# A change to a kernel

A Trainium2 kernel in raw Bass. Each change is traced through the code before it is run; then its result is given, and at the end why.

## The inputs

The reference program's inputs, by name, type and shape:

~~~text
x: float32 [50000, 128]
src: int32 [50000]
dst: int32 [50000]
L0_gnn_coeffs_t: float32 [3]
L0_gnn_lin_weight: float32 [3, 128, 128]
L0_gnn_lin_bias: float32 [3, 128]
L0_gnn_att_src: float32 [3, 1, 4, 32]
L0_gnn_att_dst: float32 [3, 1, 4, 32]
L1_gnn_W1: float32 [256, 128]
L1_gnn_b1: float32 [128]
L1_gnn_W2: float32 [128, 1]
L1_gnn_b2: float32 [1]
L1_gnn_Wl: float32 [128, 128]
L1_gnn_bl: float32 [128]
~~~

## The kernel

This version passes the check below. Parts that the changes do not touch are left out, as marked.

~~~python
import concourse.bass as bass
from concourse import mybir
from contextlib import ExitStack
F32 = mybir.dt.float32
I32 = mybir.dt.int32
ALU = mybir.AluOpType
ACT = mybir.ActivationFunctionType
AX = mybir.AxisListType
P = 128
N = 50000
E = 50000
D = 128
# ... lines 13 to 18 left out
EC = 14
T = 2 * EC * -(-E // (P * 2 * EC))
ECHUNKS = T // EC
SLOTS = EC + 1
# ... lines 23 to 26 left out
NC = 10
# ... lines 28 to 31 left out
NGROUP = 3
NGROUPS = -(-NC // NGROUP)
assert ECHUNKS % 2 == 0 and NGROUPS == 4
assert 0 < T - NCHUNKS * NC <= NGROUP
assert ((NCHUNKS - 2) // NB * NB + 2 + NB) * NC <= T + 2 * EC
# ... lines 37 to 39 left out
AGG = D + 2
RADIX = max(P, T)
def wait_past(eng, sem, value):
    if isinstance(value, int) and value <= 0:
        return
    eng.wait_ge(sem, value)
# ... lines 46 to 83 left out
class Mem:
    def __init__(self, nc, ctx):
        self.nc, self.ctx = nc, ctx
    def sb(self, name, shape, dt=F32):
        return self.ctx.enter_context(self.nc.sbuf_tensor(name, shape, dt))
    def ps(self, name, banks=1):
        return self.ctx.enter_context(self.nc.psum_tensor(name, [P, 512 * banks], F32))
# ... lines 91 to 94 left out
class Const:
    def __init__(self, m):
        self.ident = m.sb("ident", [P, P])
        self.ones = m.sb("ones", [P, P])
        self.before = m.sb("before", [P, P])
# ... lines 100 to 103 left out
        self.w1_dst = m.sb("w1_dst", [P, D])
        self.b1 = m.sb("b1", [P, D])
        self.w2 = m.sb("w2", [P, D])
        self.b2 = m.sb("b2", [P, 1])
# ... lines 108 to 126 left out
def constants(nc, m, k, coeffs, lin_weight, lin_bias, att_src, att_dst, w1, b1, w2, b2, wl, bl):
# ... lines 128 to 134 left out
    ps_w = m.ps("ps_w")
    ps_b = m.ps("ps_b")
# ... lines 137 to 139 left out
    with nc.Block() as block:
        @block.sync
        def _(sp):
            loads = [
# ... lines 144 to 147 left out
                (mix[:, :], coeffs.unsqueeze(0).to_broadcast([P, SLICES])),
                (k.w1_src[:, :], w1[0:D, :]),
                (k.w1_dst[:, :], w1[D:2 * D, :]),
                (k.b1[:, :], b1.unsqueeze(0).to_broadcast([P, D])),
                (k.w2[:, :], w2.rearrange("d one -> one d").to_broadcast([P, D])),
                (k.b2[:, :], b2.unsqueeze(0).to_broadcast([P, 1])),
                (k.wl[:, :], wl[:, :]),
                (k.bl[:, :], bl.unsqueeze(0).to_broadcast([P, D])),
# ... lines 156 to 162 left out
        def _(pool):
            wait_apart(pool, k.pool_past, filled, 1)
            nc.gpsimd.affine_select(out=k.ident[:, :], in_=k.ones[:, :], pattern=[[-1, P]], compare_op=ALU.is_equal,
# ... lines 166 to 174 left out
        def _(v):
# ... lines 176 to 194 left out
            v.tensor_copy(eye_att[:, 0:D], k.ident[:, :])
# ... lines 196 to 205 left out
def edges_in(nc, m, k, e, src, dst, flag):
# ... lines 207 to 210 left out
    ps_f = m.ps("ps_fall")
    blank, loaded, step, counted = m.sem("edges_blank"), m.sem("edges_loaded"), m.sem("falls_step"), m.sem("falls_counted")
    with nc.Block() as block:
        @block.sync
        def _(sp):
            wait_apart(sp, k.sp_past, blank, 1)
            loads = [
                (e.src[0:P - 1, 0:T], src[0:LAST_FULL].rearrange("(p t) -> p t", t=T)),
                (e.src[P - 1:P, 0:REST], src[LAST_FULL:E].unsqueeze(0)),
                (e.dst[0:P - 1, :], dst[0:LAST_FULL].rearrange("(p t) -> p t", t=T)),
                (e.dst[P - 1:P, 0:REST], dst[LAST_FULL:E].unsqueeze(0)),
                (prev[0:1, 1:T], dst[0:T - 1].unsqueeze(0)),
                (prev[1:P - 1, :], dst[T - 1:LAST_FULL - 1].rearrange("(p t) -> p t", t=T)),
                (prev[P - 1:P, 0:REST + 1], dst[LAST_FULL - 1:E].unsqueeze(0)),
# ... lines 225 to 247 left out
def edges_sorted(nc, m, k, e, flag, by_low, by_dst):
# ... lines 249 to 260 left out
    ps_c = m.ps("ps_count")
    ps_e = m.ps("ps_before")
# ... lines 263 to 344 left out
def k_ones(k, n):
    return k.ones[:, 0:1].to_broadcast([P, n])
# ... lines 347 to 390 left out
        ins = v.bn_stats(stats[0:parts, j, :], x(j))
# ... lines 392 to 403 left out
def nodes_in(nc, m, k, e, x, by_src, by_dst, pairs):
# ... lines 405 to 409 left out
    turned = [m.sb(f"turned{i}", [P, NGROUP, P]) for i in range(2)]
# ... lines 411 to 414 left out
    ps_t = [m.ps(f"ps_t{i}") for i in range(2)]
    ps_a = [m.ps(f"ps_a{i}") for i in range(2)]
    ps_b = [m.ps(f"ps_b{i}") for i in range(2)]
    ps_e = m.ps("ps_e")
    ps_s = m.ps("ps_s")
# ... lines 420 to 424 left out
    norm_done, turn_done, turn_kept, mul_done, mul_kept = (
# ... lines 426 to 436 left out
    with nc.Block() as block:
# ... lines 438 to 467 left out
        def _(v):
# ... lines 469 to 509 left out
            def keep(ch, g):
# ... lines 511 to 513 left out
                v.tensor_tensor(src_rows[ch.buf][0:p, j:j + n, :], ps_a[b][0:p, 0:n * XT].rearrange("p (j f) -> p j f", j=n),
                                k.proj_bias[0:p, 0:XT].unsqueeze(1).to_broadcast([p, n, XT]), op=ALU.add)
                v.tensor_tensor(pair_rows[ch.buf][0:p, j:j + n, D:PAIR],
                                ps_b[b][0:p, 0:n * D].rearrange("p (j f) -> p j f", j=n),
                                k.b1[0:p, :].unsqueeze(1).to_broadcast([p, n, D]), op=ALU.add).then_inc(mul_kept, 1)
            def keep_scores(ch):
# ... lines 520 to 522 left out
                v.tensor_tensor(e_scores[:, 0:cols, :], ps_s[:, 0:cols * HEADS].rearrange("p (j f) -> p j f", j=cols),
                                small[ch.buf][:, 6, NC:NC + cols].unsqueeze(2).to_broadcast([P, cols, HEADS]),
                                op=ALU.mult).then_inc(e_read, 1)
                v.wait_ge(e_read, ch.c + 1)
                v.tensor_tensor(dst_rows[ch.buf][:, 0:cols, D:XD], e_scores[:, 0:cols, :],
                                k.proj_bias[:, XT:XT + HEADS].unsqueeze(1).to_broadcast([P, cols, HEADS]),
                                op=ALU.add).then_inc(e_kept, 1)
            def body(now, _1, soon):
                if soon:
                    statistics(soon)
                for g in range(NGROUPS):
                    if now and g < now.groups():
                        keep(now, g)
# ... lines 536 to 543 left out
        def _(act):
            def turn(ch, g):
# ... lines 546 to 549 left out
                act.activation(turned[b][:, 0:n, 0:p], ps_t[b][:, 0:n * D].rearrange("p (j f) -> p j f", j=n)[:, :, 0:p],
                               ACT.Copy).then_inc(turn_kept, 1)
# ... lines 552 to 556 left out
            def norm(ch, g):
                p, s = ch.parts, small[ch.buf]
                q, b, j0, n = ch.group(g)
                for j in range(j0, j0 + n):
                    act.activation(src_rows[ch.buf][0:p, j, 0:D], pair_rows[ch.buf][0:p, j, 0:D], ACT.Relu,
                                   bias=s[0:p, 7, j:j + 1], scale=s[0:p, 6, j:j + 1])
                j0, n = edge_group(ch, g)
                for j in range(j0, j0 + n):
                    ins = act.activation(centred[ch.buf][:, j, :], dst_rows[ch.buf][:, j, 0:D], ACT.Relu,
                                         bias=s[:, 8, NC + j:NC + j + 1])
                ins.then_inc(norm_done, 1)
            def body(now, next_, soon):
# ... lines 569 to 571 left out
                for g in range(NGROUPS):
# ... lines 573 to 576 left out
                    if soon and g == 1:
                        act.wait_ge(varied, soon.c + 1)
                        for p, t in sections(soon):
                            ins = act.activation(small[soon.buf][0:p, 5, t], small[soon.buf][0:p, 4, t], ACT.Sqrt,
                                                 bias=k.eps[0:p, :])
# ... lines 582 to 584 left out
        def _(pe):
            def turn_over(ch, g):
# ... lines 587 to 589 left out
                wait_past(pe, turn_kept, q - 1)
                for i in range(n):
                    ins = pe.transpose(ps_t[b][:, i * D:i * D + p], src_rows[ch.buf][0:p, j + i, 0:D], k.ident[0:p, 0:p])
# ... lines 593 to 595 left out
                for i in range(n):
                    ins = pe.transpose(ps_e[:, i * D:(i + 1) * D], centred[ch.buf][:, j + i, :], k.ident[:, :])
                ins.then_inc(e_turn_done, 1)
            def multiply(ch, g):
                p = ch.parts
                q, b, j, n = ch.group(g)
                pe.wait_ge(turn_kept, q + 1)
                wait_past(pe, mul_kept, q - 1)
                for i in range(n):
                    pe.matmul(ps_a[b][0:p, i * XT:(i + 1) * XT], turned[b][:, i, 0:p], k.proj[:, 0:XT], start=True, stop=True)
                    ins = pe.matmul(ps_b[b][0:p, i * D:(i + 1) * D], turned[b][:, i, 0:p], k.w1_src[:, :], start=True, stop=True)
# ... lines 607 to 626 left out
def attention(nc, m, k, e, by_src, by_dst, pairs, h_rev, sums, joint):
    HALF = EC // 2
# ... lines 629 to 635 left out
    score_in = m.sb("score_in", [P, HEADS, SLOTS])
    reset_in = m.sb("reset_in", [P, HEADS, SLOTS])
    peak = m.sb("peak", [P, HEADS, SLOTS])
    gap = m.sb("gap", [P, 2, HEADS, EC])
    fade = m.sb("fade", [P, HEADS, SLOTS])
    weight = m.sb("weight", [P, HEADS, SLOTS])
    total = m.sb("total", [P, HEADS, SLOTS])
    over = m.sb("over", [P, HEADS, EC])
    fades = m.sb("fades", [P, D, SLOTS])
    part = m.sb("part", [P, D, SLOTS])
    acc = m.sb("acc", [P, D, SLOTS])
# ... lines 647 to 653 left out
    turned = [m.sb(f"at_turned{i}", [P, HALF, P]) for i in range(2)]
    zeros = m.sb("zeros", [P, EC * AGG])
    ps_t = [m.ps(f"at_ps_t{i}", 2) for i in range(2)]
    ps_p = [m.ps(f"at_ps_p{i}", 2) for i in range(2)]
# ... lines 658 to 661 left out
    zeroed, ready, set_up = m.sem("at_zeroed"), m.sem("at_indices"), m.sem("at_set_up")
# ... lines 663 to 665 left out
    norm_done, turn_done, turn_kept, mul_done, rows_done, scanned = (
# ... lines 667 to 671 left out
    with nc.Block() as block:
# ... lines 673 to 698 left out
        def _(sp):
            wait_apart(sp, k.sp_past, set_up, 1)
# ... lines 701 to 718 left out
        def _(v):
# ... lines 720 to 729 left out
            v.memset(zeros[:, :], 0.0).then_inc(set_up, 1)
            v.wait_ge(set_up, 1)
            def chunk(c, b, turn):
# ... lines 733 to 739 left out
                v.tensor_copy(score_in[:, :, 0:1], peak[:, :, EC:SLOTS])
                v.tensor_copy(weight[:, :, 0:1], total[:, :, EC:SLOTS])
                v.tensor_copy(part[:, :, 0:1], acc[:, :, EC:SLOTS])
                v.tensor_copy(reset_in[:, :, 1:SLOTS], e.reset[:, cols].unsqueeze(1).to_broadcast([P, HEADS, EC])).then_inc(step, 1)
# ... lines 744 to 748 left out
                v.scalar_tensor_tensor(out=score_in[:, :, 1:SLOTS], in0=score[:, :, :], scalar=SLOPE, in1=score[:, :, :],
# ... lines 750 to 755 left out
                v.tensor_tensor(score[:, :, :], peak[:, :, 0:EC], reset_in[:, :, 1:SLOTS], op=ALU.add).then_inc(step, 1)
                v.tensor_tensor(gap[:, 1, :, :], score_in[:, :, 1:SLOTS], peak[:, :, 1:SLOTS], op=ALU.subtract)
                at(4)
                v.tensor_tensor(gap[:, 0, :, :], score[:, :, :], peak[:, :, 1:SLOTS], op=ALU.subtract).then_inc(gaps, 1)
# ... lines 760 to 763 left out
                v.tensor_tensor(part[:, :, 1:SLOTS].rearrange("p (h f) j -> p h f j", h=HEADS),
                                xs[:, :, 0:D].rearrange("p j (h f) -> p h f j", h=HEADS),
                                weight[:, :, 1:SLOTS].unsqueeze(2).to_broadcast([P, HEADS, CH, EC]),
                                op=ALU.mult).then_inc(step, 1)
                v.wait_ge(scanned, 3 * c + 2)
                v.tensor_scalar(over[:, :, :], total[:, :, 1:SLOTS], 1e-16, None, op0=ALU.add).then_inc(step, 1)
# ... lines 770 to 776 left out
                v.tensor_tensor(mixed[:, :, :].rearrange("p j (h f) -> p h f j", h=HEADS),
                                acc[:, :, 1:SLOTS].rearrange("p (h f) j -> p h f j", h=HEADS),
                                score[:, :, :].unsqueeze(2).to_broadcast([P, HEADS, CH, EC]),
# ... lines 780 to 800 left out
                v.tensor_tensor(caught[:, :, :], acc[:, :, 1:SLOTS], mark.unsqueeze(1).to_broadcast([P, D, EC]), op=ALU.mult)
                v.tensor_tensor(few[:, 0, :, :], peak[:, :, 1:SLOTS], mark.unsqueeze(1).to_broadcast([P, HEADS, EC]), op=ALU.mult)
                v.tensor_tensor(few[:, 1, :, :], total[:, :, 1:SLOTS], mark.unsqueeze(1).to_broadcast([P, HEADS, EC]),
# ... lines 804 to 812 left out
                for half in range(2):
                    js = slice(half * HALF, half * HALF + HALF)
                    v.wait_ge(mul_done, 2 * c + half + 1)
                    v.tensor_tensor(out[:, js, D:PAIR], ps_p[half][:, 0:HALF * D].rearrange("p (j f) -> p j f", j=HALF),
                                    k.b1[:, :].unsqueeze(1).to_broadcast([P, HALF, D]), op=ALU.add).then_inc(rows_done, 1)
# ... lines 818 to 820 left out
            v.tensor_copy(joint["tail"][:, D + HEADS:D + 2 * HEADS], total[:, :, EC]).then_inc(set_up, 1)
            v.wait_ge(set_up, 2)
        @block.scalar
        def _(act):
            def chunk(c, b, turn):
                act.wait_ge(gaps, c + 1)
                act.activation(fade[:, :, 1:SLOTS], gap[:, 0, :, :], ACT.Exp).then_inc(fade_done, 1)
                act.activation(weight[:, :, 1:SLOTS], gap[:, 1, :, :], ACT.Exp).then_inc(weight_done, 1)
                act.wait_ge(fade_done, c + 1)
                act.activation(fades[:, :, :].rearrange("p (h f) j -> p h f j", h=HEADS),
                               fade[:, :, :].unsqueeze(2).to_broadcast([P, HEADS, CH, SLOTS]), ACT.Copy).then_inc(spread, 1)
                act.wait_ge(varied, c + 1)
                act.activation(small[:, 5, :], small[:, 4, :], ACT.Sqrt, bias=k.eps[:, :]).then_inc(rooted, 1)
# ... lines 834 to 837 left out
                for half in range(2):
                    for j in range(half * HALF, (half + 1) * HALF):
                        ins = act.activation(h_rows[b][:, EC - 1 - j, :], out_rows[b][:, j, 0:D], ACT.Relu,
                                             bias=small[:, 7, j:j + 1], scale=small[:, 6, j:j + 1])
                    ins.then_inc(norm_done, 1)
                for half in range(2):
                    act.wait_ge(turn_done, 2 * c + half + 1)
                    wait_past(act, mul_done, 2 * c + half - 1)
                    act.activation(turned[half][:, :, :], ps_t[half][:, 0:HALF * P].rearrange("p (j f) -> p j f", j=HALF),
                                   ACT.Copy).then_inc(turn_kept, 1)
            edge_chunks(act, chunk)
        @block.tensor
        def _(pe):
            def chunk(c, b, turn):
                for half in range(2):
                    pe.wait_ge(norm_done, 2 * c + half + 1)
                    wait_past(pe, turn_kept, 2 * c + half - 1)
                    for i in range(HALF):
                        ins = pe.transpose(ps_t[half][:, i * P:(i + 1) * P], h_rows[b][:, EC - 1 - (half * HALF + i), :], k.ident[:, :])
                    ins.then_inc(turn_done, 1)
                for half in range(2):
                    pe.wait_ge(turn_kept, 2 * c + half + 1)
                    wait_past(pe, rows_done, 2 * c + half - 1)
                    for i in range(HALF):
                        ins = pe.matmul(ps_p[half][:, i * D:(i + 1) * D], turned[half][:, i, :], k.w1_src[:, :], start=True, stop=True)
                    ins.then_inc(mul_done, 1)
            edge_chunks(pe, chunk)
def joints(nc, m, k, e, x, pairs, h_rev, joint):
# ... lines 866 to 869 left out
    same = [m.sb(f"j_same{i}", [P, 2, P]) for i in range(2)]
# ... lines 871 to 887 left out
    ps_k = m.ps("j_ps_k")
    ps_m = m.ps("j_ps_m", 2)
    ps_s = m.ps("j_ps_s", 1)
    ps_h = m.ps("j_ps_h")
    step, turned, peaks, weighed, gathered, out, stage, muls, acts = (
# ... lines 893 to 895 left out
    keyed, indexed, masked, summed, normed_, h_kept, ready = (
# ... lines 897 to 899 left out
    with nc.Block() as block:
        @block.vector
        def _(v):
# ... lines 903 to 918 left out
            v.wait_ge(turned, 1)
            keys = ps_k[:, 0:2 * P].rearrange("p (a f) -> p a f", a=2)
            for i in range(2):
                link(v.tensor_scalar(same[i][:, :, :], keys, key[:, i:i + 1], None, op0=ALU.is_equal))
            v.sem_inc(masked, 1)
            for i in range(2):
                link(v.tensor_scalar(pen[:, :, :], same[i][:, :, :], -1.0, BIG, op0=ALU.add, op1=ALU.mult))
                v.wait_ge(peaks, 1)
                link(v.tensor_tensor(cand[:, :, :], ps_m[:, :].rearrange("p (h a) -> p h a", h=HEADS),
                                     pen[:, :, :].rearrange("p a f -> p (a f)").unsqueeze(1).to_broadcast([P, HEADS, 2 * P]), op=ALU.add))
# ... lines 929 to 932 left out
            for i in range(2):
                v.tensor_tensor(scaled[:, i, 0:D].rearrange("p (h f) -> p h f", h=HEADS),
                                part[i][:, 0:D].rearrange("p (h f) -> p h f", h=HEADS),
                                fac[:, i, :].unsqueeze(2).to_broadcast([P, HEADS, CH]), op=ALU.mult)
                link(v.tensor_tensor(scaled[:, i, D:W], part[i][:, D + HEADS:D + 2 * HEADS], fac[:, i, :], op=ALU.mult))
            v.sem_inc(stage, 1)
            v.tensor_tensor(scrap[:, :], same[0][:, 0, :], k.upto[:, :], op=ALU.mult)
            link(v.tensor_reduce(cnt[:, 1:2], same[1][:, 0, :], AX.X, ALU.max))
# ... lines 941 to 955 left out
            for i in range(2):
# ... lines 957 to 959 left out
                link(v.tensor_tensor(rows[i][:, 0:D].rearrange("p (h f) -> p h f", h=HEADS),
                                     got[:, 0:D].rearrange("p (h f) -> p h f", h=HEADS),
                                     fac[:, i, :].unsqueeze(2).to_broadcast([P, HEADS, CH]), op=ALU.mult))
                link(v.tensor_tensor(rows[i][:, 0:D], rows[i][:, 0:D], xrow[i][:, 0:D], op=ALU.add))
            norm_stats(v, lambda j: rows[j][:, 0:D], stats, P, range(2)).then_inc(normed_, 1)
            norm_moments(v, stats, small, normed_, 0, P, 2)
            link(v.scalar_tensor_tensor(out=small[:, 4, :], in0=small[:, 3, :], scalar=0.25, in1=small[:, 2, :],
                                        op0=ALU.mult, op1=ALU.add))
            v.sem_inc(stage, 1)
            v.wait_ge(acts, 1)
            link(v.reciprocal(small[:, 6, :], small[:, 5, :]))
            link(v.scalar_tensor_tensor(out=small[:, 7, :], in0=small[:, 0, :], scalar=-0.5, in1=small[:, 6, :],
                                        op0=ALU.mult, op1=ALU.mult))
            v.sem_inc(stage, 1)
            v.wait_ge(muls, 2)
            for i in range(2):
                link(v.tensor_copy(hT[i][:, :], ps_h[:, i * P:(i + 1) * P]))
            v.sem_inc(stage, 1)
            v.wait_ge(muls, 4)
            for i in range(2):
                link(v.tensor_tensor(rows[i][:, D:PAIR], ps_h[:, 256 + i * D:256 + (i + 1) * D], k.b1[:, :], op=ALU.add))
            v.sem_inc(ready, 1)
        @block.scalar
        def _(act):
            act.wait_ge(stage, 1)
            act.activation(fac[:, :, :], fac[:, :, :], ACT.Exp).then_inc(weighed, 1)
            act.wait_ge(stage, 3)
            act.activation(small[:, 5, :], small[:, 4, :], ACT.Sqrt, bias=k.eps[:, :]).then_inc(acts, 1)
            act.wait_ge(stage, 4)
            for i in range(2):
                act.activation(h[i][:, :], rows[i][:, 0:D], ACT.Relu, bias=small[:, 7, i:i + 1],
                               scale=small[:, 6, i:i + 1]).then_inc(h_kept, 1)
        @block.tensor
        def _(pe):
            pe.wait_ge(keyed, 1)
            for i in range(2):
                ins = pe.transpose(ps_k[:, i * P:(i + 1) * P], key[:, i:i + 1].to_broadcast([P, P]), k.ident[:, :])
            ins.then_inc(turned, 1)
            for hd in range(HEADS):
                for i in range(2):
                    ins = pe.transpose(ps_m[:, (2 * hd + i) * P:(2 * hd + i + 1) * P],
                                       part[i][:, D + hd:D + hd + 1].to_broadcast([P, P]), k.ident[:, :])
            ins.then_inc(peaks, 1)
            pe.wait_ge(masked, 1)
            pe.wait_ge(stage, 2)
            for i in range(2):
                for j in range(2):
                    ins = pe.matmul(ps_s[:, i * W:(i + 1) * W], same[j][:, i, :], scaled[:, j, :], start=(j == 0), stop=(j == 1))
            ins.then_inc(summed, 1)
            for i in range(2):
                pe.wait_ge(h_kept, 2)
                pe.transpose(ps_h[:, i * P:(i + 1) * P], h[i][:, :], k.ident[:, :]).then_inc(muls, 1)
            pe.wait_ge(stage, 5)
            for i in range(2):
                pe.matmul(ps_h[:, 256 + i * D:256 + (i + 1) * D], hT[i][:, :], k.w1_src[:, :], start=True, stop=True).then_inc(muls, 1)
        @block.gpsimd
        def _(pool):
            wait_apart(pool, k.pool_past, indexed, 1)
            for i in range(2):
                pool.indirect_dma_start(xrow[i][:, :], None, x[:, :],
                                        bass.IndirectOffsetOnAxis(key_at[i][:, 0:1], 0)).then_inc(gathered, 16)
            wait_apart(pool, k.pool_past, ready, 1)
            for i in range(2):
                pool.indirect_dma_start(pairs[:, :], bass.IndirectOffsetOnAxis(put[i][:, 0:1], 0), rows[i][:, :], None,
                                        bounds_check=N - 1, oob_is_err=False).then_inc(out, 16)
            pool.indirect_dma_start(h_rev.rearrange("p t f -> (p t) f"), bass.IndirectOffsetOnAxis(h_put[:, 0:1], 0),
                                    h[1][:, :], None, bounds_check=P * T - 1, oob_is_err=False).then_inc(out, 16)
            wait_apart(pool, k.pool_past, out, 48)
        @block.sync
        def _(sp):
            wait_apart(sp, k.sp_past, h_kept, 2)
            sp.dma_start(h_rev[:, 0:1, :].rearrange("p one f -> p (one f)"), h[0][:, :]).then_inc(tails_out, 16)
            wait_apart(sp, k.sp_past, tails_out, 16)
def messages(nc, m, k, e, halves, h_rev, sums):
    TG = 4
    tgroups = [(j, min(TG, EC - j)) for j in range(0, EC, TG)]
    NT = len(tgroups)
    VG = 3
    vgroups = [(j, min(VG, EC - j)) for j in range(0, EC, VG)]
    NV = len(vgroups)
    h_in = [m.sb(f"me_h{i}", [P, EC, D]) for i in range(2)]
    prod = [m.sb(f"me_prod{i}", [P, EC, D]) for i in range(2)]
    out = [m.sb(f"me_out{i}", [P, EC, AGG]) for i in range(2)]
    at_in = [m.sb(f"me_at{i}", [P, EC], I32) for i in range(2)]
# ... lines 1044 to 1050 stand in the diff
    cnt = [m.sb(f"me_cnt{i}", [P, EC]) for i in range(2)]
    once = m.sb("me_once", [P, EC])
    less = m.sb("me_less", [P, EC])
# ... lines 1054 to 1064 stand in the diff
    ready, set_up, ends_in, keep_in, scanned = (m.sem("me_indices"), m.sem("me_set_up"), m.sem("me_ends_in"),
                                                m.sem("me_keep_in"), m.sem("me_scanned"))
    turn_done, turn_kept, q_done, q_kept, r_done, r_kept = (m.sem("me_turn_done"), m.sem("me_turn_kept"), m.sem("me_q_done"),
                                                            m.sem("me_q_kept"), m.sem("me_r_done"), m.sem("me_r_kept"))
    step, dotted, masked, msg_done, to_done, v_done, v_kept, free = (
        m.sem("me_step"), m.sem("me_dotted"), m.sem("me_masked"), m.sem("me_msg_done"), m.sem("me_to_done"),
        m.sem("me_v_done"), m.sem("me_v_kept"), m.sem("me_out_free"))
    STEPS = 3 + NT
    PER = EC // 2
    assert NT % 2 == 0
    def chunks_but_last(eng, body):
        body(0, 0, 0)
        body(1, 1, 0)
        with eng.Fori(1, ECHUNKS // 2 - 1) as k:
            body(2 * k, 0, k)
            body(2 * k + 1, 1, k)
        body(ECHUNKS - 2, 0, ECHUNKS // 2 - 1)
        body(ECHUNKS - 1, 1, ECHUNKS // 2 - 1, after=False)
    with nc.Block() as block:
        @block.gpsimd
        def _(pool):
            def pick(b, j):
                pool.indirect_dma_start(prod[b][:, j, :], None, halves[:, :],
                                        bass.IndirectOffsetOnAxis(at_in[b][:, j:j + 1], 0)).then_inc(picked[b], 16)
            def add(c, b, j):
                wait_apart(pool, k.pool_past, added[j % 2], 16 * (PER * c + j // 2))
                pool.indirect_dma_start(sums[j % 2][:, :], bass.IndirectOffsetOnAxis(at_out[b][:, j:j + 1], 0),
                                        out[b][:, j, :], None, compute_op=ALU.add).then_inc(added[j % 2], 16)
            def chunk(c, b, ahead=True):
                if ahead:
                    wait_apart(pool, k.pool_past, ready, c + 3)
                    pick(b, 0)
                wait_apart(pool, k.pool_past, v_kept, NV * c + NV)
                wait_apart(pool, k.pool_past, to_done, c + 1)
                for j in range(EC):
                    add(c, b, j)
                    if ahead and j + 1 < EC:
                        pick(b, j + 1)
            for b in range(2):
                wait_apart(pool, k.pool_past, ready, b + 1)
                for j in range(EC):
                    pick(b, j)
            chunk(0, 0)
            chunk(1, 1)
            with pool.Fori(1, ECHUNKS // 2 - 1) as t:
                chunk(2 * t, 0)
                chunk(2 * t + 1, 1)
            chunk(ECHUNKS - 2, 0, ahead=False)
            chunk(ECHUNKS - 1, 1, ahead=False)
            for b in range(2):
                wait_apart(pool, k.pool_past, added[b], 16 * PER * ECHUNKS)
        @block.sync
        def _(sp):
            def chunk(c, b, turn):
                wait_apart(sp, k.sp_past, ends_in, c - 1)
                sp.dma_start(h_in[b][:, :, :], h_rev[:, bass.ds(c * EC, EC), :]).then_inc(landed[b], 16)
            edge_chunks(sp, chunk)
        @block.vector
        def _(v):
            def indices(c, b):
                v.tensor_copy(keys[b][:, :], e.key_rev[:, bass.ds(c * EC, EC)])
                v.tensor_copy(at_in[b][:, :], e.pick_rev[:, bass.ds(c * EC, EC)]).then_inc(ready, 1)
            def match(c, b):
                for g, (j0, n) in enumerate(tgroups):
                    v.wait_ge(r_done, NT * c + g + 1)
                    if g == 0:
# ... lines 1131 to 1137 stand in the diff
            for b in range(2):
                indices(b, b)
            v.memset(keep[:, :, 0:1], 0.0)
            v.memset(xn[1][:, :, :], 0.0)
            v.memset(msg[:, :, D + 1:AGG], 1.0).then_inc(set_up, 1)
            v.wait_ge(set_up, 1)
            match(0, 0)
            def chunk(c, b, turn, after=True):
                base = c * STEPS
                def at(n):
                    v.wait_ge(step, base + n)
                wait_past(v, scanned, c)
                v.wait_ge(ends_in, c + 1)
# ... lines 1151 to 1157 stand in the diff
                v.tensor_scalar(once[:, :], cnt[b][:, :], 1.0, None, op0=ALU.is_equal)
                v.tensor_scalar(less[:, :], keys[b][:, :], k.trash[:, :], None, op0=ALU.subtract).then_inc(step, 1)
                at(2)
                v.tensor_tensor(to_f[:, :], once[:, :], less[:, :], op=ALU.mult).then_inc(step, 1)
                if after:
                    match(c + 1, 1 - b)
                at(3)
                if not (isinstance(c, int) and c < 2):
                    for table in range(2):
                        v.wait_ge(added[table], 16 * PER * (c - 1))
                v.tensor_scalar(at_out[b][:, :], to_f[:, :], k.trash[:, :], None, op0=ALU.add).then_inc(to_done, 1)
                v.wait_ge(picked[b], 16 * EC * (turn + 1))
                z = prod[b]
# ... lines 1171 to 1177 stand in the diff
                                           in1=k.w2[:, :].unsqueeze(1).to_broadcast([P, n, D]), op0=ALU.max,
                                           op1=ALU.mult).then_inc(step, 1)
                at(3 + NT)
                v.tensor_reduce(logit[:, :], z[:, :, :], AX.X, ALU.add).then_inc(dotted, 1)
                v.wait_ge(dotted, c + 1)
# ... lines 1183 to 1191 stand in the diff
            def spread(c, b, turn):
                act.wait_ge(landed[b], 16 * (turn + 1))
                wait_past(act, scanned, c)
# ... lines 1195 to 1219 stand in the diff
        def _(pe):
# ... lines 1221 to 1238 stand in the diff
                for g, (j, n) in enumerate(tgroups):
# ... lines 1240 to 1257 stand in the diff
    x1 = [m.sb(f"no_x{i}", [P, NC, D]) for i in range(NB_OUT)]
    sum_a = [m.sb(f"no_a{i}", [P, NC, AGG]) for i in range(NB_OUT)]
    sum_b = [m.sb(f"no_b{i}", [P, NC, AGG]) for i in range(NB_OUT)]
    mixed = [m.sb(f"no_mixed{i}", [P, NC, D]) for i in range(NB_OUT)]
    turned = [m.sb(f"no_turned{i}", [P, NGROUP, P]) for i in range(2)]
    stats = [m.sb(f"no_stats{i}", [P, NC, 6]) for i in range(NB_OUT)]
    small = [m.sb(f"no_small{i}", [P, 12, NC]) for i in range(NB_OUT)]
    ps_t = [m.ps(f"no_ps_t{i}") for i in range(2)]
    ps_y = [m.ps(f"no_ps_y{i}") for i in range(2)]
    landed = m.sems("no_landed", NB_OUT)
    stored = m.sems("no_stored", NB_OUT)
    moments, varied, rooted, scaled, biased, norm_done = (m.sem("no_moments"), m.sem("no_varied"), m.sem("no_rooted"),
                                                          m.sem("no_scaled"), m.sem("no_biased"), m.sem("no_norm_done"))
    summed, step, mixed_done, turn_done, turn_kept, mul_done, y_done, clipped, res_done = (
        m.sem("no_summed"), m.sem("no_step"), m.sem("no_mixed_done"), m.sem("no_turn_done"), m.sem("no_turn_kept"),
        m.sem("no_mul_done"), m.sem("no_y_done"), m.sem("no_clipped"), m.sem("no_res_done"))
    STEPS = 3
    with nc.Block() as block:
        @block.sync
        def _(sp):
            def body(now, *ahead):
                coming = ahead[-1]
                if coming:
                    wait_apart(sp, k.sp_past, stored[coming.buf], 16 * coming.turn)
                    for to, table, width in ((x1, pairs, D), (sum_a, sums[0], AGG), (sum_b, sums[1], AGG)):
                        sp.dma_start(to[coming.buf][0:coming.parts, 0:coming.tiles, :],
                                     coming.rows(table, slice(0, width))).then_inc(landed[coming.buf], 16)
                if now:
                    wait_apart(sp, k.sp_past, res_done, now.c + 1)
                    sp.dma_start(now.rows(out, slice(0, D)), x1[now.buf][0:now.parts, 0:now.tiles, :]).then_inc(stored[now.buf], 16)
            node_chunks(sp, body, lead=NB_OUT - 2, buffers=NB_OUT)
            for h in range(NB_OUT):
                wait_apart(sp, k.sp_past, stored[h], 16 * uses(h, NB_OUT))
        @block.gpsimd
        def _(pool):
            def body(now, _1, _2, _3, coming):
                if coming:
                    p, n, a = coming.parts, coming.tiles, sum_a[coming.buf]
                    wait_apart(pool, k.pool_past, landed[coming.buf], 48 * (coming.turn + 1))
                    pool.tensor_tensor(a[0:p, 0:n, :], a[0:p, 0:n, :], sum_b[coming.buf][0:p, 0:n, :], op=ALU.add).then_inc(summed, 1)
                if now:
                    p, n, r = now.parts, now.tiles, x1[now.buf]
                    wait_apart(pool, k.pool_past, clipped, now.c + 1)
                    pool.tensor_tensor(r[0:p, 0:n, :], sum_a[now.buf][0:p, 0:n, 0:D], r[0:p, 0:n, :],
                                       op=ALU.add).then_inc(res_done, 1)
            node_chunks(pool, body, lead=4, buffers=NB_OUT)
        @block.vector
        def _(v):
            def stats_of(ch, g):
                q, b, j, n = ch.group(g)
                ins = norm_stats(v, lambda j: x1[ch.buf][0:ch.parts, j, :], stats[ch.buf], ch.parts, range(j, j + n))
                if g == ch.groups() - 1:
                    ins.then_inc(moments, 1)
            def mix(ch, g):
                p, s = ch.parts, small[ch.buf]
                q, b, j0, n = ch.group(g)
                for j in range(j0, j0 + n):
                    ins = v.scalar_tensor_tensor(out=mixed[ch.buf][0:p, j, :], in0=sum_a[ch.buf][0:p, j, 0:D],
                                                 scalar=s[0:p, 10, j:j + 1], in1=mixed[ch.buf][0:p, j, :], op0=ALU.mult,
                                                 op1=ALU.add)
                ins.then_inc(mixed_done, 1)
            def finish(ch, g):
                q, b, j, n = ch.group(g)
                v.wait_ge(mul_done, q + 1)
                v.tensor_tensor(sum_a[ch.buf][0:ch.parts, j:j + n, 0:D],
                                ps_y[b][0:ch.parts, 0:n * D].rearrange("p (j f) -> p j f", j=n),
                                k.bl[0:ch.parts, :].unsqueeze(1).to_broadcast([ch.parts, n, D]), op=ALU.add).then_inc(y_done, 1)
            def scales(ch, part):
                p, n, s, a = ch.parts, ch.tiles, small[ch.buf], sum_a[ch.buf]
                st = stats[ch.buf][0:p, 0:n, :]
                if part == 0:
                    v.wait_ge(moments, 3 * ch.c + 1)
                    v.tensor_tensor(s[0:p, 0, 0:n], st[:, :, 1], st[:, :, 4], op=ALU.add)
                    v.tensor_tensor(s[0:p, 1, 0:n], st[:, :, 1], st[:, :, 4], op=ALU.subtract)
                    v.tensor_tensor(s[0:p, 2, 0:n], st[:, :, 2], st[:, :, 5], op=ALU.add).then_inc(moments, 1)
                elif part == 1:
                    v.wait_ge(moments, 3 * ch.c + 2)
                    v.tensor_tensor(s[0:p, 3, 0:n], s[0:p, 1, 0:n], s[0:p, 1, 0:n], op=ALU.mult)
                    v.tensor_scalar(s[0:p, 2, 0:n], s[0:p, 2, 0:n], 1.0 / D, None, op0=ALU.mult).then_inc(moments, 1)
                    v.wait_ge(summed, ch.c + 1)
# ... lines 1338 to 1374 left out
        def _(act):
            def turn(ch, g):
# ... lines 1377 to 1380 left out
                act.activation(turned[b][:, 0:n, 0:p], ps_t[b][:, 0:n * P].rearrange("p (j f) -> p j f", j=n)[:, :, 0:p],
                               ACT.Copy).then_inc(turn_kept, 1)
            def root(ch):
                p, n, s = ch.parts, ch.tiles, small[ch.buf]
                act.wait_ge(varied, ch.c + 1)
                act.activation(s[0:p, 5, 0:n], s[0:p, 4, 0:n], ACT.Sqrt, bias=k.eps[0:p, :]).then_inc(rooted, 1)
# ... lines 1387 to 1390 left out
            def norm(ch, g):
                p, s = ch.parts, small[ch.buf]
                q, b, j0, n = ch.group(g)
                for j in range(j0, j0 + n):
                    ins = act.activation(mixed[ch.buf][0:p, j, :], x1[ch.buf][0:p, j, :], ACT.Relu,
                                         bias=s[0:p, 7, j:j + 1], scale=s[0:p, 6, j:j + 1])
# ... lines 1397 to 1413 left out
        def _(pe):
            def multiply(ch, g):
                p = ch.parts
                q, b, j, n = ch.group(g)
                pe.wait_ge(turn_kept, q + 1)
                wait_past(pe, y_done, q - 1)
                for i in range(n):
                    y = ps_y[b][0:p, i * D:(i + 1) * D]
                    ins = pe.matmul(y, turned[b][:, i, 0:p], k.wl[:, :], start=True, stop=True)
                ins.then_inc(mul_done, 1)
            def turn_over(ch, g):
# ... lines 1425 to 1427 left out
                wait_past(pe, turn_kept, q - 1)
                for i in range(n):
                    ins = pe.transpose(ps_t[b][:, i * P:i * P + p], mixed[ch.buf][0:p, j + i, :], k.ident[0:p, 0:p])
# ... lines 1431 to 1442 left out
def program(nc, x, src, dst, coeffs, lin_weight, lin_bias, att_src, att_dst, w1, b1, w2, b2, wl, bl, out):
# ... lines 1444 to 1449 left out
    sums = [scratch(f"sums{i}", [P * T, AGG]) for i in range(2)]
    by_low, by_key = (scratch(name, [P * T, 2], I32) for name in ("edges_by_low", "edges_by_dst"))
    with ExitStack() as outer:
# ... lines 1453 to 1461 left out
        run(constants, coeffs, lin_weight, lin_bias, att_src, att_dst, w1, b1, w2, b2, wl, bl)
# ... lines 1463 to 1487 left out
~~~

## The check

Each version is built for the chip and then run in the instruction-level simulator with its race detector on. The run must end, and the outputs must be finite and agree with the reference within bounds. A version can fail by a data race, a semaphore race, a deadlock, NaN or inf, wrong values, a read of memory that it has not written, or a refusal by the build. The simulator fills memory that was never written with NaN and refuses most reads of bytes that still belong to an earlier tile.

## Change 1, to the kernel above

~~~diff
--- before.py
+++ after.py
@@ -1044,7 +1044,6 @@
     at_out = [m.sb(f"me_to{i}", [P, EC], I32) for i in range(2)]
     keys = [m.sb(f"me_keys{i}", [P, EC]) for i in range(2)]
     ends = m.sb("me_ends", [P, D, SLOTS])
-    keep = m.sb("me_keep", [P, D, SLOTS])
     xn = [m.sb(f"me_xn{i}", [P, D, SLOTS]) for i in range(2)]
     turned = [m.sb(f"me_turned{i}", [P, TG, P]) for i in range(2)]
     same = [m.sb(f"me_same{i}", [P, EC, P]) for i in range(2)]
@@ -1054,11 +1053,14 @@
     to_f = m.sb("me_to_f", [P, EC])
     logit = m.sb("me_logit", [P, EC])
     msg = m.sb("me_msg", [P, EC, AGG])
-    mask = m.sb("me_mask", [P, EC])
-    ps_t = [m.ps(f"me_ps_t{i}") for i in range(2)]
-    ps_q = [m.ps(f"me_ps_q{i}") for i in range(2)]
-    ps_r = [m.ps(f"me_ps_r{i}") for i in range(2)]
-    ps_v = [m.ps(f"me_ps_v{i}") for i in range(2)]
+    ps_t = m.ps("me_ps_t")
+    ps_q = m.ps("me_ps_q")
+    ps_r = m.ps("me_ps_r")
+    ps_v = m.ps("me_ps_v")
+    held = m.ps("me_held", 4)
+    keep = held[:, 0:D * SLOTS].rearrange("p (f j) -> p f j", f=D)
+    mask = held[:, D * SLOTS:D * SLOTS + EC]
+    assert D * SLOTS + EC <= 4 * 512
     landed = m.sems("me_landed", 2)
     picked = m.sems("me_picked", 2)
     added = m.sems("me_added", 2)
@@ -1131,7 +1133,7 @@
                         wait_past(v, v_done, NV * (c - 1))
                     for i in range(n):
                         j = j0 + i
-                        ins = v.scalar_tensor_tensor(out=same[b][:, j, :], in0=ps_r[g % 2][:, i * P:(i + 1) * P],
+                        ins = v.scalar_tensor_tensor(out=same[b][:, j, :], in0=ps_r[:, i * P:(i + 1) * P],
                                                      scalar=keys[b][:, j:j + 1], in1=k.upto[:, :],
                                                      op0=ALU.is_equal, op1=ALU.mult, accum_out=cnt[b][:, j:j + 1])
                     ins.then_inc(r_kept, 1)
@@ -1151,7 +1153,7 @@
                 v.tensor_copy(ends[:, :, 0:1], xn[1 - b][:, :, EC:SLOTS]).then_inc(step, 1)
                 v.wait_ge(keep_in, c + 1)
                 at(1)
-                v.tensor_tensor_scan(xn[b][:, :, :].rearrange("p f j -> p (f j)"), keep[:, :, :].rearrange("p f j -> p (f j)"),
+                v.tensor_tensor_scan(xn[b][:, :, :].rearrange("p f j -> p (f j)"), held[:, 0:D * SLOTS],
                                      ends[:, :, :].rearrange("p f j -> p (f j)"), 0.0, op0=ALU.mult,
                                      op1=ALU.add).then_inc(scanned, 1)
                 v.wait_ge(r_kept, NT * (c + 1))
@@ -1171,7 +1173,7 @@
                 for g, (j, n) in enumerate(tgroups):
                     js = slice(j, j + n)
                     v.wait_ge(q_done, NT * c + g + 1)
-                    v.tensor_tensor(z[:, js, :], z[:, js, :], ps_q[g % 2][:, 0:n * D].rearrange("p (j f) -> p j f", j=n),
+                    v.tensor_tensor(z[:, js, :], z[:, js, :], ps_q[:, 0:n * D].rearrange("p (j f) -> p j f", j=n),
                                     op=ALU.add).then_inc(q_kept, 1)
                     v.wait_ge(q_kept, NT * c + g + 1)
                     v.scalar_tensor_tensor(out=z[:, js, :], in0=z[:, js, :], scalar=0.0,
@@ -1183,9 +1185,9 @@
                 indices(c + 2, b)
                 v.wait_ge(masked, c + 1)
                 wait_past(v, v_done, NV * c)
-                v.tensor_copy(msg[:, :, D:D + 1], mask[:, :].unsqueeze(2))
+                v.tensor_copy(msg[:, :, D:D + 1], mask.unsqueeze(2))
                 v.tensor_tensor(msg[:, :, 0:D], xn[b][:, :, 1:SLOTS].rearrange("p f j -> p j f"),
-                                mask[:, :].unsqueeze(2).to_broadcast([P, EC, D]), op=ALU.mult).then_inc(msg_done, 1)
+                                mask.unsqueeze(2).to_broadcast([P, EC, D]), op=ALU.mult).then_inc(msg_done, 1)
             chunks_but_last(v, chunk)
         @block.scalar
         def _(act):
@@ -1195,25 +1197,26 @@
                 act.activation(ends[:, :, 1:SLOTS].rearrange("p f j -> p j f"), h_in[b][:, :, :], ACT.Copy).then_inc(ends_in, 1)
                 act.activation(keep[:, :, 1:SLOTS], e.go_on_rev[:, bass.ds(c * EC, EC)].unsqueeze(1).to_broadcast([P, D, EC]),
                                ACT.Copy).then_inc(keep_in, 1)
+            act.wait_ge(set_up, 1)
             spread(0, 0, 0)
             def chunk(c, b, turn, after=True):
                 for g, (j, n) in enumerate(tgroups):
                     act.wait_ge(turn_done, NT * c + g + 1)
                     wait_past(act, q_done, NT * c + g - 1)
-                    act.activation(turned[g % 2][:, 0:n, :], ps_t[g % 2][:, 0:n * P].rearrange("p (j f) -> p j f", j=n),
+                    act.activation(turned[g % 2][:, 0:n, :], ps_t[:, 0:n * P].rearrange("p (j f) -> p j f", j=n),
                                    ACT.Copy).then_inc(turn_kept, 1)
                 if after:
                     spread(c + 1, 1 - b, turn + b)
                 act.wait_ge(dotted, c + 1)
                 wait_past(act, msg_done, c)
-                act.activation(mask[:, :], logit[:, :], ACT.Sigmoid, bias=k.b2[:, :]).then_inc(masked, 1)
+                act.activation(mask, logit[:, :], ACT.Sigmoid, bias=k.b2[:, :]).then_inc(masked, 1)
                 if not (isinstance(c, int) and c < 2):
                     for table in range(2):
                         act.wait_ge(added[table], 16 * PER * (c - 1))
                 for g, (j, n) in enumerate(vgroups):
                     q = NV * c + g
                     act.wait_ge(v_done, q + 1)
-                    act.activation(out[b][:, j:j + n, :], ps_v[(NV * b + g) % 2][:, 0:n * AGG].rearrange("p (j f) -> p j f", j=n),
+                    act.activation(out[b][:, j:j + n, :], ps_v[:, 0:n * AGG].rearrange("p (j f) -> p j f", j=n),
                                    ACT.Copy).then_inc(v_kept, 1)
             chunks_but_last(act, chunk)
         @block.tensor
@@ -1221,18 +1224,18 @@
             def rows_of_keys(c, b):
                 pe.wait_ge(ready, c + 1)
                 for g, (j, n) in enumerate(tgroups):
-                    wait_past(pe, r_kept, NT * c + g - 1)
+                    wait_past(pe, r_kept, NT * c + g)
                     for i in range(n):
-                        ins = pe.transpose(ps_r[g % 2][:, i * P:(i + 1) * P], keys[b][:, j + i:j + i + 1].to_broadcast([P, P]),
+                        ins = pe.transpose(ps_r[:, i * P:(i + 1) * P], keys[b][:, j + i:j + i + 1].to_broadcast([P, P]),
                                            k.ident[:, :])
                     ins.then_inc(r_done, 1)
             rows_of_keys(0, 0)
             def chunk(c, b, turn, after=True):
                 def turn_over(g):
                     j, n = tgroups[g]
-                    wait_past(pe, turn_kept, NT * c + g - 1)
+                    wait_past(pe, turn_kept, NT * c + g)
                     for i in range(n):
-                        ins = pe.transpose(ps_t[g % 2][:, i * P:(i + 1) * P], xn[b][:, :, 1 + j + i], k.ident[:, :])
+                        ins = pe.transpose(ps_t[:, i * P:(i + 1) * P], xn[b][:, :, 1 + j + i], k.ident[:, :])
                     ins.then_inc(turn_done, 1)
                 pe.wait_ge(scanned, c + 1)
                 turn_over(0)
@@ -1240,18 +1243,18 @@
                     if g + 1 < NT:
                         turn_over(g + 1)
                     pe.wait_ge(turn_kept, NT * c + g + 1)
-                    wait_past(pe, q_kept, NT * c + g - 1)
+                    wait_past(pe, q_kept, NT * c + g)
                     for i in range(n):
-                        ins = pe.matmul(ps_q[g % 2][:, i * D:(i + 1) * D], turned[g % 2][:, i, :], k.w1_dst[:, :], start=True, stop=True)
+                        ins = pe.matmul(ps_q[:, i * D:(i + 1) * D], turned[g % 2][:, i, :], k.w1_dst[:, :], start=True, stop=True)
                     ins.then_inc(q_done, 1)
-                    if g == 1 and after:
+                    if g == 0 and after:
                         rows_of_keys(c + 1, 1 - b)
                 pe.wait_ge(msg_done, c + 1)
                 for g, (j, n) in enumerate(vgroups):
                     q = NV * c + g
-                    wait_past(pe, v_kept, q - 1)
+                    wait_past(pe, v_kept, q)
                     for i in range(n):
-                        ins = pe.matmul(ps_v[(NV * b + g) % 2][:, i * AGG:(i + 1) * AGG], same[b][:, j + i, :], msg[:, j + i, :], start=True, stop=True)
+                        ins = pe.matmul(ps_v[:, i * AGG:(i + 1) * AGG], same[b][:, j + i, :], msg[:, j + i, :], start=True, stop=True)
                     ins.then_inc(v_done, 1)
             chunks_but_last(pe, chunk)
 def nodes_out(nc, m, k, pairs, sums, out):
~~~

### Trace

1. The diff, in order.
- Buffers: SBUF `keep` and `mask` go. The pairs `ps_t`, `ps_q`, `ps_r`, `ps_v` become one bank each, and `held` takes four banks, with `keep` and `mask` as views of it.
- `match`: reads `ps_r` without an index.
- Scan: first operand becomes `held[:, 0:D * SLOTS]`.
- Vector `q` loop: reads the single `ps_q`.
- Message: reads `mask` as a PSUM view.
- Scalar: new `act.wait_ge(set_up, 1)`; reads the single `ps_t` and `ps_v`; writes `keep` and `mask` to PSUM.
- Tensor: the waits on `r_kept`, `turn_kept`, `q_kept` and `v_kept` each rise by one; `rows_of_keys(c + 1, ...)` moves from `g == 1` to `g == 0`.

2. Space and shapes. `m.ps` gives `512 * banks` fp32 columns, so the new total is 1+1+1+1+4 = 8 banks, the same eight as the four removed pairs. `D * SLOTS` = 128*15 = 1920, plus EC = 14 gives 1934, under 2048. Widest use of a single bank: 4*128 = 512 for `ps_t`, `ps_q`, `ps_r`; 3*130 = 390 for `ps_v`. The sum closes with all of PSUM used and nothing over.

3. Are the new operands legal? All are fp32. The scan takes `held` from PSUM and `ends` from SBUF; the message multiply takes `xn` from SBUF and `mask` from PSUM. The Trainium skill's PSUM page allows VectorE one tensor input from PSUM, and that is what each has. The ScalarE writes (`keep[:, :, 1:SLOTS]`, `mask`) and the VectorE memset of `keep[:, :, 0:1]` are 4-byte writes, which that page allows. No GpSimd or DMA line names `keep`, `mask` or `held`. Spanning banks: the scan covers 3.75 banks; the passing code already reads 7*128 columns of a two-bank tensor in `ps_t[half][:, 0:HALF * P]`, and the skill's advanced-details page states that one instruction may read several banks. A ScalarE or VectorE write across banks is an access pattern along the partition inside one tensor; the one-bank limit is stated for matmul outputs, and no matmul writes `held`. Slicing a rearranged view occurs in `...rearrange(...)[:, :, 0:p]`.

4. Is each byte of `held` written before it is read? Column 0 of each row of `keep` comes from `v.memset(keep[:, :, 0:1], 0.0)`, and vector waits `set_up` 1 before the scan. Columns 1 to 14 come from `spread(0, 0, 0)`, and the scan waits `keep_in` c+1. `mask` is written before `masked` c+1, which the message waits on. No matmul touches these banks, so the written-bits play no part.

5. The memset and `spread(0)` now share banks on two engines. `act.wait_ge(set_up, 1)` precedes `spread(0, 0, 0)`; `set_up` is raised on the third memset of the strict-FIFO vector queue, after the `keep` one. Can that wait hang? Vector reaches it after `indices(0, 0)` and `indices(1, 1)`, which wait on nothing. One increment, threshold 1, so the value is met only one way.

6. Bank 3 of `held` spans columns 1536 to 2047: the tail of `keep` (1536 to 1919) and `mask` (1920 to 1933). The PSUM page says two engines in one bank and quadrant collide even on different columns, so every vector/scalar pair needs an order.
- Scan c against `spread(c+1)`: `wait_past(act, scanned, c + 1)` holds scalar back.
- Scan c against the `mask` write of c: that write follows `spread(c+1)` in the scalar queue and also waits `dotted` c+1.
- `mask` write of c against vector: after `dotted`, vector runs `indices` in SBUF until `v.wait_ge(masked, c + 1)`; no access to `held`.
- `mask` read of c against the `keep` write of `spread(c+2)`: scalar first finishes its chunk c, whose `act.wait_ge(v_done, q + 1)` needs a matmul that waited `msg_done` c+1. The read is then complete.
- `mask` read of c against `spread(c+1)`: scalar issued that spread before the `mask` write of c, and `masked` c+1 follows it in a FIFO queue.
- `mask` write of c+1 against read of c: `wait_past(act, msg_done, c + 1)`.
All pairs are ordered.

7. The single banks: does each writer wait for every earlier reader? NT = 4 (4,4,4,2), NV = 5 (3,3,3,3,2).
- `ps_t`: group g waits `turn_kept` 4c+g; c=0: none,1,2,3; c=1: 4,5,6,7. Each value counts all earlier copies.
- `ps_q`: `q_kept` 4c+g, all earlier vector reads.
- `ps_r`: `r_kept` 4c+g, likewise.
- `ps_v`: `v_kept` q = 5c+g; at c=1, g=0 this is 5, all of chunk 0.
The readers wait `turn_done`, `q_done`, `r_done`, `v_done` at one more. A bank therefore has one engine at a time. `turned` keeps two buffers, and its `wait_past(act, q_done, NT * c + g - 1)` still guards slot reuse.

8. Tighter waits may close a cycle. Vector in chunk c runs `match(c + 1, 1 - b)` before its `q` loop, so `q_kept` 4c+1 comes only after four rows of `r_done` for c+1. Tensor at g=0 waits `q_kept` 4c (last chunk's), multiplies, then issues `rows_of_keys(c + 1)`. At g=1 it waits `q_kept` 4c+1. With the rows placed at `g == 0`, they come before that wait. Had they stayed at `g == 1`, tensor would wait for vector and vector for tensor; the move removes it.

9. Inside the rows: c=0, so `rows_of_keys(1)` waits `r_kept` 4,5,6,7. Value 4 is `match(0, 0)`, done before vector's scan 0. Then `r_done` 5 lets vector raise `r_kept` 5, and so on alternately. `match(1)` waits `v_done` 5*0, none; at c=2, `match(3)` waits `v_done` 10, chunks 0 and 1, which tensor has issued before chunk 2. `ready` c+2 is met by the two initial `indices` calls and then by vector in chunk c-1.

10. Transposes and copies: at iteration g tensor runs `turn_over(g + 1)`, waiting `turn_kept` 4c+g+1. Scalar's copy g needs `turn_done` 4c+g+1, already issued, and `q_done` 4c+g-1, while tensor has issued 4c+g. No cycle. Scalar reaches the copies of chunk c only after finishing chunk c-1, whose `v_done` waits tensor has served. At c=0, vector between `match(1)` and `q` waits only `step` and `picked`; from c=2 it waits `added` 112*(c-1), meaning pool's chunk c-2, whose `v_kept` and `to_done` are behind it.

11. The `v` groups: tensor at g waits `v_kept` 5c+g; scalar serves group g-1 after its `added` wait for c >= 2, which needs pool through chunk c-2 only. That pool chunk needs `ready` c+1, given by `indices(c)` in vector's chunk c-2. The final chunk has `after=False`, so no rows, `match` or `spread` run, in agreement on all three engines.

12. Values: the same numbers pass through fp32 PSUM instead of fp32 SBUF. Could an old `ps_v` alternation be needed for data? Each group is `start=True, stop=True`, read wholly before the next. Nothing accumulates across groups.

13. Weighing. No fault was met in space, legality, order or progress. The riskiest new access is scalar's `keep` and `mask` writing in the bank vector reads, closed by `wait_past(act, scanned, c)`, `v.wait_ge(masked, c + 1)` and the `v_done` wait; the deadlock risk is closed by `if g == 0 and after:`. The forecast is a pass, with a small remainder for an operand rule on multi-bank writes.

Verdict before the run: it passes the check (chance of passing: 88 in 100).

### Result

The version passed the check. It also gave the right result on a Trainium2 chip.

## Why change 1 passed

A near version failed with a data race:

~~~text
PsumBankConflict: PSUM bank conflict (core 0): Activation WRITE(me_held) and the earlier DVE WRITE(me_held) both use PSUM bank 4, partitions 0-31, and nothing orders them: the earlier instruction is DVE instruction #3144 and engine Activation is only synchronized with DVE instructions through #3139.
Prior Instruction I-6404 : DVE Memset out=[dt.float32@me_held_set:[[2048, 128], [15, 128]]] mode=Const constant=0 
Current Instruction I-6859 : ACT Activation out=[dt.float32@me_held_set+1:[[2048, 128], [15, 128], [1, 14]]] in=[dt.float32@e_go_on_rev_set:[[392, 128], [0, 128], [1, 14]], 0, 1, 0] func=ActivationFunctionType.Copy  update:S[me_keep_in]++1
~~~

From that version to this one:

~~~diff
--- before.py
+++ after.py
@@ -1198,4 +1198,5 @@
                 act.activation(keep[:, :, 1:SLOTS], e.go_on_rev[:, bass.ds(c * EC, EC)].unsqueeze(1).to_broadcast([P, D, EC]),
                                ACT.Copy).then_inc(keep_in, 1)
+            act.wait_ge(set_up, 1)
             spread(0, 0, 0)
             def chunk(c, b, turn, after=True):
@@ -1247,5 +1248,5 @@
                         ins = pe.matmul(ps_q[:, i * D:(i + 1) * D], turned[g % 2][:, i, :], k.w1_dst[:, :], start=True, stop=True)
                     ins.then_inc(q_done, 1)
-                    if g == 1 and after:
+                    if g == 0 and after:
                         rows_of_keys(c + 1, 1 - b)
                 pe.wait_ge(msg_done, c + 1)
~~~

The easiest place to break is the start. `v.memset(keep[:, :, 0:1], 0.0)` on VectorE and the `keep[:, :, 1:SLOTS]` activation of `spread(0, 0, 0)` on ScalarE write disjoint columns, 0 and 1 to 14 of each row of 15. While `keep` was the SBUF tensor `me_keep`, those disjoint bytes needed no order. As views of `held` they lie in the same PSUM banks.

The deciding rule is the PSUM page's, and the message reports the same: two engines must not use one bank and quadrant at once, even on different columns. The near version lacked `act.wait_ge(set_up, 1)`. Its message names the pair exactly: DVE Memset I-6404, pattern `[15, 128]`, against ACT Activation I-6859 at `me_held_set+1`, in bank 4, partitions 0-31, with Activation synchronized only through DVE #3139 and the memset at #3144. The near version also kept `if g == 1 and after:`; by step 8 that order would deadlock, but this message does not report it, and the move to `g == 0` has no part in the bank conflict.

The added wait closes this: `set_up` is raised on the `msg` memset, after the `keep` memset in the vector queue. Later spreads wait on `scanned`, and the `mask` write and read are ordered by `masked` and `msg_done`.

The passing version gave the right result on the chip. The near version on the chip is not run; the PSUM page predicts harm if the two accesses overlap in time.

The trace in hindsight. The forecast was right. Step 5 decided it: it asked what orders the memset and `spread(0)` and closed on `act.wait_ge(set_up, 1)`, the wait whose absence the near message shows. Step 6 carried the bank rule through the later pairs; its orders recount. Recounted: 1920 + 14 = 1934, eight banks, NT = 4, NV = 5, 16*7 = 112. Step 13's small remainder for multi-bank writes could have been narrowed: the skill's SBUF page reports float32 PSUM writes by VectorE and ScalarE whose second block lands in the next bank of the same partition. This result settles it for these operands, in the simulator and on the chip. Step 13 named the later `keep` and `mask` writes as riskiest and left out the start pair that the near version broke.

To carry over. When a buffer moves from SBUF to PSUM, recheck every pair of accesses by VectorE and ScalarE per bank and quadrant, including one-time initial writes to disjoint columns that needed no order in SBUF.
